# A change to a kernel

A Trainium2 kernel in Tile for eight cores. Each change is traced through the code before it is run; then its result is given, and at the end why.

## The inputs

From the reference program:

~~~python
kernel_name = 'mk_adj_ffn_d1_adj_r2_e4d03a'
~~~

The reference program's inputs, by name, type and shape, before any split over the cores:

~~~text
x: bfloat16 [16, 512, 256]
adj: bfloat16 [16, 512, 512]
L0_gnn_W1: bfloat16 [512, 256]
L0_gnn_b1: bfloat16 [512]
L0_gnn_gamma: bfloat16 [512]
L0_gnn_beta: bfloat16 [512]
L0_gnn_W2: bfloat16 [256, 512]
L0_gnn_b2: bfloat16 [256]
L0_ffn_weight: bfloat16 [256, 256]
~~~

## The kernel

This version passes the check below.

~~~python
import concourse.bass as bass
from concourse import mybir
from concourse.libnrt import PhysicalAddress, get_dma_mask_from_physical, logical_to_physical_core_id
BF = mybir.dt.bfloat16
F32 = mybir.dt.float32
ALU = mybir.AluOpType
ACT = mybir.ActivationFunctionType
AX = mybir.AxisListType
ET = mybir.EngineType
PSUM = bass.MemoryType.PSUM
GROUPS = [list(range(8))]
EPS = 1e-5
FMAX = 448.0
SPLIT = 2.0 ** 20
GRID = 1.5 * 2.0 ** 14
FLT_MIN = 1.1754944e-38
def input_shard_spec():
    ax = ("core_a", "core_b", "hbm")
    return {"x": (ax, None, None), "adj": (ax, None, None)}
def kernel(tc, ins, outs):
    nc = tc.nc
    out = outs[0]
    x, adj = ins["x"], ins["adj"]
    V, A, G, T = nc.vector, nc.scalar, nc.gpsimd, nc.tensor
    with (
        tc.tile_pool(name="const", bufs=1) as cp,
        tc.tile_pool(name="work", bufs=1) as wp,
        tc.tile_pool(name="ps", bufs=6, space=PSUM) as ps,
        tc.tile_pool(name="ps2", bufs=2, space=PSUM) as ps2,
    ):
        def ct(shape, dt, name):
            return cp.tile(shape, dt, name=name)
        def two(shape, dt, name):
            return [wp.tile(shape, dt, name=f"{name}{b}") for b in range(2)]
        def big(shape, dt, name):
            return ps.tile(shape, dt, tag="big", name=name)
        def misc(shape, dt, name):
            return ps2.tile(shape, dt, tag="misc", name=name)
        aT = two([128, 4, 512], BF, "aT")
        x_sb = two([128, 4, 256], BF, "x")
        wf_sb = ct([128, 2, 256], BF, "wf")
        rows = ct([12, 128], BF, "rows")
        b2_bc = ct([128, 256], BF, "b2bc")
        identf = ct([128, 128], F32, "identf")
        ident = ct([128, 128], BF, "ident")
        ones = ct([128, 128], BF, "ones")
        onesf = ct([1, 128], F32, "onesf")
        meanw = ct([128, 128], BF, "meanw")
        epst = ct([128, 1], F32, "epst")
        W1T = ct([128, 2, 512], BF, "W1T")
        W2T = ct([128, 4, 256], BF, "W2T")
        W2g = ct([128, 4, 256], BF, "W2g")
        gw = ct([128, 4, 256], BF, "gw")
        colb = ct([128, 4], BF, "colb")
        cols = ct([128, 12], F32, "cols")
        bW2 = ct([128, 256], F32, "bW2")
        wq = ct([128, 512], BF, "wq")
        osw = ct([128, 1], F32, "osw")
        HT = [[wp.tile([128, 512], BF, name=f"HT{b}{k}") for k in range(4)] for b in range(2)]
        HB = [[wp.tile([128, 512], BF, name=f"HB{b}{k}") for k in range(4)] for b in range(2)]
        S = [[wp.tile([128, 512], BF, name=f"S{b}{k}") for k in range(4)] for b in range(2)]
        uT = [[wp.tile([128, 512], BF, name=f"uT{b}{k}") for k in range(2)] for b in range(2)]
        hT = [[wp.tile([128, 512], BF, name=f"hT{b}{k}") for k in range(4)] for b in range(2)]
        hq = [[wp.tile([128, 512], BF, name=f"hq{b}{k}") for k in range(4)] for b in range(2)]
        xw = [[wp.tile([128, 512], BF, name=f"xw{b}{k}") for k in range(2)] for b in range(2)]
        x1 = [[wp.tile([128, 256], F32, name=f"x1{b}{k}") for k in range(4)] for b in range(2)]
        x2 = [[wp.tile([128, 512], F32, name=f"x2{b}{k}") for k in range(2)] for b in range(2)]
        xn = two([128, 4, 256], BF, "xn")
        xr = two([128, 4, 256], F32, "xr")
        xb = two([128, 4, 256], F32, "xb")
        cnt = two([128, 4], F32, "cnt")
        be = [two([128, 2], F32, f"be{b}") for b in range(2)]
        dr = two([128, 4], F32, "dr")
        Dn = two([128, 4], F32, "Dn")
        Dnb = two([128, 512], F32, "Dnb")
        st1 = two([128, 4, 6], F32, "st1")
        mv1 = two([128, 4, 2], F32, "mv1")
        sd1 = two([128, 4], F32, "sd1")
        rs1 = two([128, 4], F32, "rs1")
        hs = two([128, 4], F32, "hs")
        hv = two([128, 4], F32, "hv")
        sdh = two([128, 4], F32, "sdh")
        rsh = two([128, 4], F32, "rsh")
        Dh = two([128, 4], BF, "Dh")
        s2 = two([128, 4], F32, "s2")
        vs2 = two([128, 4], F32, "vs2")
        sd2 = two([128, 4], F32, "sd2")
        r2 = two([128, 4], F32, "r2")
        nb2 = two([128, 4], F32, "nb2")
        rmax = two([128, 4], F32, "rmax")
        lmx = wp.tile([128, 9], F32, name="lmx")
        eng = {ET.PE, ET.DVE, ET.Activation, ET.Pool, ET.SP}
        def ht_v(b, k):
            V.tensor_scalar(HT[b][k][:], aT[b][:, k, :], 0.0, 0.0, op0=ALU.not_equal, op1=ALU.add, accum_out=cnt[b][:, k:k + 1])
        def be1_v(b, h):
            V.tensor_scalar(be[b][h][:], cnt[b][:, 2 * h:2 * h + 2], 1.0, None, op0=ALU.max)
        def be2_v(b, h):
            V.reciprocal(be[b][h][:], be[b][h][:])
        def hb_g(b, k):
            G.tensor_scalar(HB[b][k][:], HT[b][k][:], be[b][k // 2][:, k % 2:k % 2 + 1], None, op0=ALU.mult)
        def hb_a(b, k):
            A.mul(HB[b][k][:], HT[b][k][:], be[b][k // 2][:, k % 2:k % 2 + 1])
        def hb_v(b, k):
            V.tensor_scalar(HB[b][k][:], HT[b][k][:], be[b][k // 2][:, k % 2:k % 2 + 1], None, op0=ALU.mult)
        pds = [None, None]
        def pd_mm(b):
            pds[b] = misc([128, 4], F32, f"pd{b}")
            for t in range(4):
                for k in range(4):
                    T.matmul(pds[b][:, t:t + 1], HT[b][k][:, t * 128:(t + 1) * 128], aT[b][:, k, 0:1],
                             start=(k == 0), stop=(k == 3))
        def dn1_v(b):
            V.tensor_scalar(dr[b][:], pds[b][:], FLT_MIN, None, op0=ALU.max)
        def dn2_v(b):
            V.reciprocal(dr[b][:], dr[b][:])
        def dn3_v(b):
            V.scalar_tensor_tensor(Dn[b][:], pds[b][:], 0.0, dr[b][:], op0=ALU.is_gt, op1=ALU.mult)
        def dn4_v(b):
            V.tensor_copy(Dh[b][:], Dn[b][:])
        def pb_mm(b):
            pb = big([128, 512], F32, f"pb{b}")
            for t in range(4):
                T.matmul(pb[:, t * 128:(t + 1) * 128], Dh[b][:, t:t + 1].to_broadcast([128, 128]), ident[:], start=True, stop=True)
            A.copy(Dnb[b][:], pb[:])
        pss = [None, None]
        def s_alloc(b):
            pss[b] = [big([128, 512], F32, f"pS{b}{i}") for i in range(4)]
        def s_mm(b, k, last):
            for i in range(4):
                T.matmul(pss[b][i][:, i * 128:], HB[b][k][:, i * 128:(i + 1) * 128], HT[b][k][:, i * 128:], start=(k == 0), stop=last)
        def s_ev(b):
            for i in range(4):
                A.copy(S[b][i][:, i * 128:], pss[b][i][:, i * 128:])
        def s_tr(b):
            p = big([128, 768], BF, f"pST{b}")
            for i in range(3):
                for j in range(i + 1, 4):
                    o = (0, 0, 128, 384)[j] + i * 128
                    T.transpose(p[:, o:o + 128], S[b][i][:, j * 128:(j + 1) * 128], ident[:])
            for j in range(1, 4):
                o = (0, 0, 128, 384)[j]
                A.copy(S[b][j][:, 0:j * 128], p[:, o:o + j * 128])
        def bn_v(b, t):
            V.bn_stats(st1[b][:, t, :], x_sb[b][:, t, :])
        def bna_v(b):
            for t in range(4):
                V.bn_aggr(mv1[b][:, t, :], st1[b][:, t, :])
        def ln1_sd(b):
            A.activation(sd1[b][:], mv1[b][:, :, 1], ACT.Sqrt, bias=epst[:])
        def rs1_v(b):
            V.reciprocal(rs1[b][:], sd1[b][:])
        def xn_v(b, t):
            V.tensor_scalar(xn[b][:, t, :], x_sb[b][:, t, :], mv1[b][:, t, 0:1], rs1[b][:, t:t + 1],
                            op0=ALU.subtract, op1=ALU.mult)
        def residual(b):
            G.tensor_tensor(xr[b][:], xb[b][:], xn[b][:], op=ALU.add)
        def xplus(b):
            G.tensor_tensor(xb[b][:], x_sb[b][:], b2_bc[:].unsqueeze(1).to_broadcast([128, 4, 256]), op=ALU.add)
        pcs = []
        def rows_mm():
            pcs.append(misc([128, 12], BF, "pc"))
            T.transpose(pcs[0][:], rows[:], ident[0:12, 0:12])
        def gw_a():
            for k in range(4):
                A.mul(gw[:, k, :], W2T[:, k, :], cols[:, 4 + k:5 + k])
        pms = []
        def pm_mm():
            pm = big([128, 2, 256], F32, "pm")
            pms.append(pm)
            for k in range(4):
                T.matmul(pm[:, 0, :], meanw[:], gw[:, k, :], start=(k == 0), stop=(k == 3))
            for k in range(4):
                T.matmul(pm[:, 1, :], colb[:, k:k + 1].to_broadcast([128, 128]), W2T[:, k, :], start=(k == 0), stop=(k == 3))
            A.copy(bW2[:], pm[:, 1, :])
        def w2g_v():
            V.tensor_tensor(W2g[:], gw[:], pms[0][:, 0, :].unsqueeze(1).to_broadcast([128, 4, 256]), op=ALU.subtract)
        wm = ct([128, 1], F32, "wm")
        wm1 = ct([1, 1], F32, "wm1")
        ws = ct([128, 1], F32, "ws")
        ws17 = ct([128, 1], F32, "ws17")
        wqc = ct([128, 512], BF, "wqc")
        wqd = ct([128, 512], BF, "wqd")
        wv = ct([128, 512], F32, "wv")
        wm2 = ct([128, 2], F32, "wm2")
        def wffn_a(k):
            V.tensor_reduce(wm2[:, k:k + 1], wf_sb[:, k, :], axis=AX.X, op=ALU.max, apply_absolute_value=True)
        def wffn_b():
            pwf = misc([1, 128], F32, "wfr")
            T.transpose(pwf[:], wm[:], identf[:])
            V.tensor_reduce(wm1[:], pwf[:], axis=AX.X, op=ALU.max)
        def wffn_c():
            pb = misc([128, 1], F32, "wfb")
            T.matmul(pb[:], onesf[:], wm1[:], start=True, stop=True)
            V.tensor_scalar(osw[:], pb[:], 1e-12, 1.0 / FMAX, op0=ALU.max, op1=ALU.mult)
            V.reciprocal(ws[:], osw[:])
        wflat = wf_sb[:].rearrange("p k o -> p (k o)")
        def wffn_d():
            V.tensor_scalar(ws17[:], ws[:], 17.0, None, op0=ALU.mult)
            V.tensor_scalar(osw[:], osw[:], 1.0 / FMAX, None, op0=ALU.mult)
        def wffn_e():
            A.activation(wqc[:], wflat, ACT.Copy, scale=ws17[:])
            A.activation(wv[:], wflat, ACT.Copy, scale=ws[:])
            G.tensor_tensor(wqd[:], wv[:], wqc[:], op=ALU.subtract)
            G.tensor_tensor(wqd[:], wqd[:], wqc[:], op=ALU.add)
        def wffn_f():
            G.tensor_scalar(wq[:], wqd[:], GRID, GRID, op0=ALU.add, op1=ALU.subtract)
        pus = [[None, None], [None, None]]
        def u_mm(b, dt):
            p = big([128, 512], F32, f"pu{b}{dt}")
            pus[b][dt] = p
            for i in range(4):
                T.matmul(p[:], xn[b][:, i, dt * 128:(dt + 1) * 128], S[b][i][:], start=(i == 0), stop=(i == 3))
        def u_v(b, dt):
            V.tensor_tensor(uT[b][dt][:], pus[b][dt][:], Dnb[b][:], op=ALU.mult)
        def conv_h(b, k):
            p = big([128, 512], F32, f"ph{b}{k}")
            for dt in range(2):
                T.matmul(p[:], W1T[:, dt, k * 128:(k + 1) * 128], uT[b][dt][:], start=(dt == 0), stop=(dt == 1))
            A.activation(hT[b][k][:], p[:], ACT.Relu, bias=cols[:, k:k + 1])
        def h_sq(b, k, e):
            e.tensor_tensor(hq[b][k][:], hT[b][k][:], hT[b][k][:], op=ALU.mult)
        pxs = [None, None]
        def x_mm(b, t2):
            p = big([128, 2, 256], F32, f"px{b}{t2}")
            pxs[b] = (pxs[b] or []) + [p]
            for j in range(2):
                t = 2 * t2 + j
                for k in range(4):
                    T.matmul(p[:, j, :], hT[b][k][:, t * 128:(t + 1) * 128], W2g[:, k, :], start=(k == 0), stop=(k == 3))
        psts = [None, None]
        def pst_mm(b):
            psts[b] = misc([128, 4, 2], F32, f"pst{b}")
            for t in range(4):
                for c, src in enumerate((hT, hq)):
                    for k in range(4):
                        T.matmul(psts[b][:, t, c:c + 1], src[b][k][:, t * 128:(t + 1) * 128], meanw[:, 0:1],
                                 start=(k == 0), stop=(k == 3))
        def hs_v(b):
            V.tensor_copy(hs[b][:], psts[b][:, :, 0])
            V.scalar_tensor_tensor(hv[b][:], hs[b][:], -1.0, hs[b][:], op0=ALU.mult, op1=ALU.mult)
            V.scalar_tensor_tensor(hv[b][:], psts[b][:, :, 1], EPS, hv[b][:], op0=ALU.add, op1=ALU.add)
            V.tensor_scalar(hv[b][:], hv[b][:], EPS, None, op0=ALU.max)
        def sdh_a(b):
            A.activation(sdh[b][:], hv[b][:], ACT.Sqrt)
        def rsh_v(b):
            V.reciprocal(rsh[b][:], sdh[b][:])
        def xw_v(b, t):
            V.scalar_tensor_tensor(xw[b][t // 2][:, (t % 2) * 256:(t % 2 + 1) * 256], pxs[b][t // 2][:, t % 2, :],
                                   rsh[b][:, t:t + 1], bW2[:], op0=ALU.mult, op1=ALU.add)
        pys = [None, None]
        def y_mm(b, head):
            pys[b] = [big([128, 2, 256], F32, f"py{b}{t2}") for t2 in range(2)]
            def one(t, i, start, stop):
                T.matmul(pys[b][t // 2][:, t % 2, :], S[b][i][:, t * 128:(t + 1) * 128],
                         xw[b][i // 2][:, (i % 2) * 256:(i % 2 + 1) * 256], start=start, stop=stop)
            for i in range(head):
                for t in range(4):
                    one(t, i, i == 0 and t % 2 == 0, False)
            for t in range(4):
                for i in range(head, 4):
                    one(t, i, i == 0, i == 3 and (head == 0 or t % 2 == 1))
        jks = two([128, 4, 256], F32, "jk")
        def x1_v(b, t):
            V.scalar_tensor_tensor(x1[b][t][:], pys[b][t // 2][:, t % 2, :], Dn[b][:, t:t + 1], xr[b][:, t, :], op0=ALU.mult,
                                   op1=ALU.add, accum_out=s2[b][:, t:t + 1])
        def sq_a(b, t):
            A.activation(jks[b][:, t, :], x1[b][t][:], ACT.Square, bias=s2[b][:, t:t + 1], scale=-256.0,
                         accum_out=vs2[b][:, t:t + 1])
        def rmax_v(b, t, n=1):
            V.tensor_reduce(rmax[b][:, t:t + n], jks[b][:, t:t + n, :], axis=AX.X, op=ALU.max)
        def var_v(b, e=V):
            e.tensor_scalar(vs2[b][:], vs2[b][:], 2.0 ** -24, EPS, op0=ALU.mult, op1=ALU.add)
        def lmx_v(b):
            V.scalar_tensor_tensor(lmx[:, 4 * b:4 * b + 4], rmax[b][:], 2.0 ** -16, r2[b][:], op0=ALU.mult, op1=ALU.mult)
        def r2_v(b):
            V.reciprocal(r2[b][:], vs2[b][:])
        def rs4_v(b):
            V.reciprocal(rs4[b][:], sd2[b][:])
        def sd2_a(b):
            A.activation(sd2[b][:], vs2[b][:], ACT.Sqrt, scale=1.0 / (FMAX * SPLIT) ** 2)
        def nb_v(b):
            V.scalar_tensor_tensor(nb2[b][:], s2[b][:], -1.0 / 256, rs4[b][:], op0=ALU.mult, op1=ALU.mult)
        def x2_a(b, t):
            A.activation(x2[b][t // 2][:, (t % 2) * 256:(t % 2 + 1) * 256], x1[b][t][:], ACT.Identity,
                         bias=nb2[b][:, t:t + 1], scale=rs4[b][:, t:t + 1])
        rs4 = two([128, 4], F32, "rs4")
        mx = wp.tile([16, 1], F32, name="mx")
        mine = wp.tile([16, 1], F32, name="mine")
        junk = ct([128, 1], F32, "junk")
        warm = ct([128, 512], BF, "warm")
        with tc.manual_schedule(engines=eng):
            xv = [x[b].rearrange("(t p) d -> p t d", t=4) for b in range(2)]
            nc.sync.dma_start_transpose(out=aT[0][:, 0:2, :], in_=adj[0][:, 0:256])
            nc.sync.dma_start_transpose(out=aT[0][:, 2:4, :], in_=adj[0][:, 256:512])
            nc.sync.dma_start_transpose(out=aT[1][:], in_=adj[1])
            nc.sync.dma_start(out=x_sb[0][:], in_=xv[0])
            nc.sync.dma_start_transpose(out=W1T[:], in_=ins["L0_gnn_W1"][:, :])
            nc.sync.dma_start_transpose(out=W2T[:], in_=ins["L0_gnn_W2"][:, :])
            nc.sync.dma_start(out=x_sb[1][:], in_=xv[1])
            nc.sync.dma_start(out=b2_bc[:], in_=ins["L0_gnn_b2"][:].unsqueeze(0).to_broadcast([128, 256]))
            nc.sync.dma_start(out=wf_sb[:], in_=ins["L0_ffn_weight"].rearrange("(k p) d -> p k d", p=128))
            G.memset(ident[:], 0.0)
            G.affine_select(out=ident[:], in_=ident[:], compare_op=ALU.not_equal, fill=1.0, base=0,
                            pattern=[[-1, 128]], channel_multiplier=1)
            V.memset(epst[:], EPS)
            V.memset(warm[:], 0.0)
            V.memset(ones[:], 1.0)
            V.memset(meanw[:], 1.0 / 512.0)
            V.memset(onesf[:], 1.0)
            V.memset(lmx[:, 8:9], 1e-24)
            A.activation(junk[:], epst[:], ACT.Sqrt)
            for j, n in enumerate(["L0_gnn_b1", "L0_gnn_gamma", "L0_gnn_beta"]):
                nc.scalar.dma_start(out=rows[4 * j:4 * j + 4, :], in_=ins[n][:].rearrange("(k p) -> k p", p=128))
            V.tensor_copy(identf[:], ident[:])
            pwarm = big([128, 512], F32, "pwarm")
            for _ in range(8):
                T.matmul(pwarm[:], warm[:, 0:128], warm[:], start=True, stop=True)
            ht_v(0, 0)
            ht_v(0, 1)
            be1_v(0, 0)
            be2_v(0, 0)
            hb_a(0, 1)
            hb_v(0, 0)
            ht_v(0, 2)
            ht_v(0, 3)
            be1_v(0, 1)
            be2_v(0, 1)
            hb_a(0, 3)
            hb_v(0, 2)
            s_alloc(0)
            for k in range(4):
                s_mm(0, k, k == 3)
            s_ev(0)
            pd_mm(0)
            rows_mm()
            ht_v(1, 0)
            ht_v(1, 1)
            ht_v(1, 2)
            be1_v(1, 0)
            ht_v(1, 3)
            be2_v(1, 0)
            hb_a(1, 1)
            be1_v(1, 1)
            hb_v(1, 0)
            be2_v(1, 1)
            hb_a(1, 3)
            dn1_v(0)
            hb_v(1, 2)
            dn2_v(0)
            bn_v(0, 0)
            dn3_v(0)
            bn_v(0, 1)
            dn4_v(0)
            bn_v(0, 2)
            bn_v(0, 3)
            bna_v(0)
            s_alloc(1)
            s_mm(1, 0, False)
            s_tr(0)
            s_mm(1, 2, False)
            s_mm(1, 1, False)
            ln1_sd(0)
            pb_mm(0)
            s_mm(1, 3, True)
            s_ev(1)
            V.tensor_copy(cols[:], pcs[0][:])
            gw_a()
            xplus(0)
            rs1_v(0)
            for t in range(4):
                xn_v(0, t)
            residual(0)
            xplus(1)
            V.tensor_copy(colb[:], cols[:, 8:12])
            bn_v(1, 0)
            u_mm(0, 0)
            pd_mm(1)
            s_tr(1)
            wffn_a(0)
            u_v(0, 0)
            u_mm(0, 1)
            bn_v(1, 1)
            wffn_a(1)
            u_v(0, 1)
            V.tensor_tensor(wm[:], wm2[:, 0:1], wm2[:, 1:2], op=ALU.max)
            bn_v(1, 2)
            bn_v(1, 3)
            bna_v(1)
            ln1_sd(1)
            dn1_v(1)
            pm_mm()
            dn2_v(1)
            conv_h(0, 0)
            wffn_b()
            for k in range(1, 4):
                conv_h(0, k)
            dn3_v(1)
            rs1_v(1)
            dn4_v(1)
            pb_mm(1)
            for t in range(4):
                xn_v(1, t)
            w2g_v()
            h_sq(0, 0, G)
            h_sq(0, 1, V)
            h_sq(0, 2, G)
            h_sq(0, 3, V)
            wffn_c()
            wffn_d()
            residual(1)
            wffn_e()
            u_mm(1, 0)
            u_v(1, 0)
            u_mm(1, 1)
            u_v(1, 1)
            x_mm(0, 0)
            pst_mm(0)
            x_mm(0, 1)
            hs_v(0)
            sdh_a(0)
            rsh_v(0)
            for t in range(4):
                xw_v(0, t)
            conv_h(1, 0)
            conv_h(1, 1)
            conv_h(1, 2)
            conv_h(1, 3)
            h_sq(1, 0, G)
            h_sq(1, 1, V)
            h_sq(1, 2, G)
            h_sq(1, 3, V)
            wffn_f()
            y_mm(0, 0)
            pst_mm(1)
            x_mm(1, 0)
            x_mm(1, 1)
            for t in range(4):
                x1_v(0, t)
            sq_a(0, 0)
            sq_a(0, 1)
            sq_a(0, 2)
            rmax_v(0, 0)
            hs_v(1)
            sdh_a(1)
            sq_a(0, 3)
            rmax_v(0, 1)
            rsh_v(1)
            var_v(0, G)
            sd2_a(0)
            for t in range(4):
                xw_v(1, t)
                (r2_v, rs4_v, nb_v, lambda b: None)[t](0)
            y_mm(1, 2)
            rmax_v(0, 2, 2)
            lmx_v(0)
            for t in range(4):
                x1_v(1, t)
                sq_a(1, t)
            rmax_v(1, 0)
            rmax_v(1, 1)
            rmax_v(1, 2)
            x2_a(0, 0)
            var_v(1)
            rmax_v(1, 3)
            r2_v(1)
            sd2_a(1)
            lmx_v(1)
            x2_a(0, 1)
            pr = misc([16, 128], F32, "lar")
            T.transpose(pr[0:9, :], lmx[:], identf[:])
            rs4_v(1)
            V.tensor_reduce(mx[0:9, :], pr[0:9, :], axis=AX.X, op=ALU.max)
            A.activation(mine[0:9, :], mx[0:9, :], ACT.Sqrt)
            nb_v(1)
            x2_a(0, 2)
            x2_a(0, 3)
            for t in range(4):
                V.tensor_scalar(x2[1][t // 2][:, (t % 2) * 256:(t % 2 + 1) * 256], x1[1][t][:], rs4[1][:, t:t + 1],
                                nb2[1][:, t:t + 1], op0=ALU.mult, op1=ALU.add)
            xT = [None] * 4
            xt0 = wp.tile([128, 512], F32, name="xt0")
            def x_tr(h):
                xT[h] = big([128, 512], F32, f"xT{h}")
                for j in range(4):
                    T.transpose(xT[h][:, j * 128:(j + 1) * 128], x2[h // 2][h % 2][:, j * 128:(j + 1) * 128], identf[:])
            x_tr(0)
            A.copy(xt0[:], xT[0][:])
            xT[0] = xt0
        every = wp.tile([1, 72], F32, name="every")
        with tc.collective(replica_groups=GROUPS, shared_outs=[every[:]], sems=1) as cc:
            (recv,) = cc.sems
            inc = cc.remote_dma_broadcast_einops(every[:], mine[0:9, :], remote_sem=recv, repeat="R p f -> S f (R p)")
            cc.wait_inc(recv, inc, acquire=[every[:]])
        CH = [(t, 1) for t in range(8)]
        NC = len(CH)
        res = [wp.tile([128, n * 256], BF, name=f"res{c}") for c, (_, n) in enumerate(CH)]
        land = [wp.tile([128, 7, n * 256], BF, name=f"land{c}") for c, (_, n) in enumerate(CH)]
        outv = out.rearrange("(r b) (t p) d -> b t p r d", b=2, t=4)
        def oview(c, r0, r1):
            return outv[c // 4, c % 4][:, r0:r1, :]
        am = wp.tile([128, 1], F32, name="am")
        sc = wp.tile([128, 1], F32, name="sc")
        osc = wp.tile([128, 1], F32, name="osc")
        with tc.collective(replica_groups=GROUPS, shared_outs=[l[:] for l in land], sems=NC) as cc:
            with tc.manual_schedule(engines={ET.PE, ET.DVE, ET.Activation}):
                pa = misc([128, 72], F32, "pa")
                T.matmul(pa[:], onesf[:], every[:], start=True, stop=True)
                x_tr(1)
                x_tr(2)
                V.tensor_reduce(am[:], pa[:], axis=AX.X, op=ALU.max)
                V.reciprocal(sc[:], am[:])
                scd = wp.tile([128, 1], F32, name="scd")
                tb = [wp.tile([128, 512], F32, name=f"tb{h}") for h in range(4)]
                xv2 = [wp.tile([128, 512], F32, name=f"xv{h}") for h in range(4)]
                xa = [wp.tile([128, 256], F32, name=f"xa{c}") for c in range(NC)]
                qT = [wp.tile([128, 256], BF, name=f"qT{c}") for c in range(NC)]
                pf = [None] * NC
                def half(tiles, c):
                    return tiles[c // 2][:, (c % 2) * 256:(c % 2 + 1) * 256]
                def mag(c, n=1):
                    A.activation(tb[c // 2][:, (c % 2) * 256:(c % 2 + n) * 256], xT[c // 2][:, (c % 2) * 256:(c % 2 + n) * 256],
                                 ACT.Abs, scale=sc[:])
                def val(c, n=1):
                    A.activation(xv2[c // 2][:, (c % 2) * 256:(c % 2 + n) * 256], xT[c // 2][:, (c % 2) * 256:(c % 2 + n) * 256],
                                 ACT.Copy, scale=scd[:])
                def up(c, d0=0, d1=256):
                    V.scalar_tensor_tensor(xa[c][:, d0:d1], half(tb, c)[:, d0:d1], GRID, half(xv2, c)[:, d0:d1], op0=ALU.max, op1=ALU.add)
                def down(c, d0=0, d1=256):
                    V.scalar_tensor_tensor(qT[c][:, d0:d1], half(tb, c)[:, d0:d1], GRID, xa[c][:, d0:d1], op0=ALU.max, op1=ALU.subtract)
                def mm(c):
                    pf[c] = big([128, 256], F32, f"pf{c}")
                    for dt in range(2):
                        T.matmul(pf[c][:], qT[c][:, dt * 128:(dt + 1) * 128], wq[:, dt * 256:(dt + 1) * 256], start=(dt == 0), stop=(dt == 1))
                def fin(c):
                    V.scalar_tensor_tensor(res[c][:], pf[c][:], osc[:], x1[c // 4][c % 4][:], op0=ALU.mult, op1=ALU.add)
                for d in (0, 128):
                    A.activation(tb[0][:, d:d + 128], xT[0][:, d:d + 128], ACT.Abs, scale=sc[:])
                V.tensor_scalar(xv2[0][:, 0:256], xT[0][:, 0:256], sc[:], 1.0 / SPLIT, op0=ALU.mult, op1=ALU.mult)
                V.tensor_scalar(scd[:], sc[:], 1.0 / SPLIT, None, op0=ALU.mult)
                mag(1)
                val(1)
                up(0, 0, 128)
                up(0, 128, 256)
                down(0, 0, 128)
                down(0, 128, 256)
                V.scalar_tensor_tensor(osc[:], am[:], -1.0, osw[:], op0=ALU.mult, op1=ALU.mult)
                mm(0)
                x_tr(3)
                for h in range(1, 4):
                    mag(2 * h, 2)
                    val(2 * h, 2)
                for c in range(1, NC):
                    up(c)
                    fin(c - 1)
                    down(c)
                    mm(c)
                fin(NC - 1)
            for arm in tc.SwitchCoreId([ET.Pool, ET.SP], n=128):
                me = arm.logical % 8
                base = arm.logical - me
                dst = logical_to_physical_core_id(base, arm.node_id_4)
                if me == 0:
                    total = sum(bin(get_dma_mask_from_physical(
                        logical_to_physical_core_id(base + r, arm.node_id_4), dst)).count("1") for r in range(1, 8))
                    cc.wait_entry_barrier(synchronizes=[l[:] for l in land])
                    def own(c):
                        nc.sync.dma_start(out=oview(c, 0, 1)[:, 0, :], in_=res[c][:])
                    own(0)
                    own(1)
                    for c in range(NC):
                        cc.wait_inc(cc.sems[c], total, acquire=[land[c][:]])
                        nc.sync.dma_start(out=oview(c, 1, 8), in_=land[c][:])
                        if 1 < c + 1 < NC:
                            own(c + 1)
                else:
                    for c in range(NC):
                        pa = PhysicalAddress.from_phys(dst, node_id=arm.node_id_4)
                        cc.remote_dma(land[c][:, me - 1, :], res[c][:], remote_sem=cc.sems[c], pid=pa.pnc,
                                      routing_id=pa.rid,
                                      dma_engine_mask=get_dma_mask_from_physical(arm.pa.phys, dst))
~~~

## The check

Each version is built for the chip and then run in the instruction-level simulator with its race detector on. The run must end, and the outputs must be finite and agree with the reference within bounds. A version can fail by a data race, a semaphore race, a deadlock, NaN or inf, wrong values, a read of memory that it has not written, or a refusal by the build. The simulator fills memory that was never written with NaN and refuses most reads of bytes that still belong to an earlier tile. Tile gives a tile its slot at its first write; tiles of one tag take their slots in the order in which the code first writes them, while other ready work may be reordered; a deadlock over slots is found when the kernel is built.

## Change 1, to the kernel above

~~~diff
--- before.py
+++ after.py
@@ -49,7 +49,7 @@
         epst = ct([128, 1], F32, "epst")
         W1T = ct([128, 2, 512], BF, "W1T")
         W2T = ct([128, 4, 256], BF, "W2T")
-        W2g = ct([128, 4, 256], BF, "W2g")
+        W2g = ct([128, 4, 257], BF, "W2g")
         gw = ct([128, 4, 256], BF, "gw")
         colb = ct([128, 4], BF, "colb")
         cols = ct([128, 12], F32, "cols")
@@ -173,7 +173,7 @@
                 T.matmul(pm[:, 1, :], colb[:, k:k + 1].to_broadcast([128, 128]), W2T[:, k, :], start=(k == 0), stop=(k == 3))
             A.copy(bW2[:], pm[:, 1, :])
         def w2g_v():
-            V.tensor_tensor(W2g[:], gw[:], pms[0][:, 0, :].unsqueeze(1).to_broadcast([128, 4, 256]), op=ALU.subtract)
+            V.tensor_tensor(W2g[:, :, 0:256], gw[:], pms[0][:, 0, :].unsqueeze(1).to_broadcast([128, 4, 256]), op=ALU.subtract)
         wm = ct([128, 1], F32, "wm")
         wm1 = ct([1, 1], F32, "wm1")
         ws = ct([128, 1], F32, "ws")
@@ -221,22 +221,38 @@
             e.tensor_tensor(hq[b][k][:], hT[b][k][:], hT[b][k][:], op=ALU.mult)
         pxs = [None, None]
         def x_mm(b, t2):
+            if b == 0:
+                pxs[0] = pxs[0] or []
+                for t in (2 * t2, 2 * t2 + 1):
+                    p = big([128, 257], F32, f"px0{t}")
+                    pxs[0].append(p)
+                    for k in range(4):
+                        T.matmul(p[:], hT[0][k][:, t * 128:(t + 1) * 128], W2g[:, k, :], start=(k == 0), stop=(k == 3))
+                return
             p = big([128, 2, 256], F32, f"px{b}{t2}")
             pxs[b] = (pxs[b] or []) + [p]
             for j in range(2):
                 t = 2 * t2 + j
                 for k in range(4):
-                    T.matmul(p[:, j, :], hT[b][k][:, t * 128:(t + 1) * 128], W2g[:, k, :], start=(k == 0), stop=(k == 3))
+                    T.matmul(p[:, j, :], hT[b][k][:, t * 128:(t + 1) * 128], W2g[:, k, 0:256], start=(k == 0), stop=(k == 3))
+        def x_ps(b, t):
+            return pxs[0][t][:, 0:256] if b == 0 else pxs[1][t // 2][:, t % 2, :]
         psts = [None, None]
         def pst_mm(b):
             psts[b] = misc([128, 4, 2], F32, f"pst{b}")
             for t in range(4):
                 for c, src in enumerate((hT, hq)):
+                    if b == 0 and c == 0:
+                        continue
                     for k in range(4):
                         T.matmul(psts[b][:, t, c:c + 1], src[b][k][:, t * 128:(t + 1) * 128], meanw[:, 0:1],
                                  start=(k == 0), stop=(k == 3))
         def hs_v(b):
-            V.tensor_copy(hs[b][:], psts[b][:, :, 0])
+            if b == 0:
+                for t in range(4):
+                    V.tensor_copy(hs[0][:, t:t + 1], pxs[0][t][:, 256:257])
+            else:
+                V.tensor_copy(hs[b][:], psts[b][:, :, 0])
             V.scalar_tensor_tensor(hv[b][:], hs[b][:], -1.0, hs[b][:], op0=ALU.mult, op1=ALU.mult)
             V.scalar_tensor_tensor(hv[b][:], psts[b][:, :, 1], EPS, hv[b][:], op0=ALU.add, op1=ALU.add)
             V.tensor_scalar(hv[b][:], hv[b][:], EPS, None, op0=ALU.max)
@@ -245,7 +261,7 @@
         def rsh_v(b):
             V.reciprocal(rsh[b][:], sdh[b][:])
         def xw_v(b, t):
-            V.scalar_tensor_tensor(xw[b][t // 2][:, (t % 2) * 256:(t % 2 + 1) * 256], pxs[b][t // 2][:, t % 2, :],
+            V.scalar_tensor_tensor(xw[b][t // 2][:, (t % 2) * 256:(t % 2 + 1) * 256], x_ps(b, t),
                                    rsh[b][:, t:t + 1], bW2[:], op0=ALU.mult, op1=ALU.add)
         pys = [None, None]
         def y_mm(b, head):
@@ -266,6 +282,13 @@
         def sq_a(b, t):
             A.activation(jks[b][:, t, :], x1[b][t][:], ACT.Square, bias=s2[b][:, t:t + 1], scale=-256.0,
                          accum_out=vs2[b][:, t:t + 1])
+        fold1 = two([128, 4, 128], F32, "fold1")
+        fold2 = two([128, 4, 64], F32, "fold2")
+        def fold_g(b, t, n):
+            G.tensor_tensor(fold1[b][:, t:t + n, :], jks[b][:, t:t + n, 0:128], jks[b][:, t:t + n, 128:256], op=ALU.max)
+            G.tensor_tensor(fold2[b][:, t:t + n, :], fold1[b][:, t:t + n, 0:64], fold1[b][:, t:t + n, 64:128], op=ALU.max)
+        def rfold_v(b, t, n):
+            V.tensor_reduce(rmax[b][:, t:t + n], fold2[b][:, t:t + n, :], axis=AX.X, op=ALU.max)
         def rmax_v(b, t, n=1):
             V.tensor_reduce(rmax[b][:, t:t + n], jks[b][:, t:t + n, :], axis=AX.X, op=ALU.max)
         def var_v(b, e=V):
@@ -292,7 +315,8 @@
             xv = [x[b].rearrange("(t p) d -> p t d", t=4) for b in range(2)]
             nc.sync.dma_start_transpose(out=aT[0][:, 0:2, :], in_=adj[0][:, 0:256])
             nc.sync.dma_start_transpose(out=aT[0][:, 2:4, :], in_=adj[0][:, 256:512])
-            nc.sync.dma_start_transpose(out=aT[1][:], in_=adj[1])
+            nc.sync.dma_start_transpose(out=aT[1][:, 0:2, :], in_=adj[1][:, 0:256])
+            nc.sync.dma_start_transpose(out=aT[1][:, 2:4, :], in_=adj[1][:, 256:512])
             nc.sync.dma_start(out=x_sb[0][:], in_=xv[0])
             nc.sync.dma_start_transpose(out=W1T[:], in_=ins["L0_gnn_W1"][:, :])
             nc.sync.dma_start_transpose(out=W2T[:], in_=ins["L0_gnn_W2"][:, :])
@@ -307,6 +331,7 @@
             V.memset(ones[:], 1.0)
             V.memset(meanw[:], 1.0 / 512.0)
             V.memset(onesf[:], 1.0)
+            V.memset(W2g[:, :, 256:257], 1.0 / 512.0)
             V.memset(lmx[:, 8:9], 1e-24)
             A.activation(junk[:], epst[:], ACT.Sqrt)
             for j, n in enumerate(["L0_gnn_b1", "L0_gnn_gamma", "L0_gnn_beta"]):
@@ -439,30 +464,33 @@
             sq_a(0, 0)
             sq_a(0, 1)
             sq_a(0, 2)
-            rmax_v(0, 0)
             hs_v(1)
             sdh_a(1)
             sq_a(0, 3)
-            rmax_v(0, 1)
             rsh_v(1)
             var_v(0, G)
+            fold_g(0, 0, 4)
             sd2_a(0)
-            for t in range(4):
-                xw_v(1, t)
-                (r2_v, rs4_v, nb_v, lambda b: None)[t](0)
+            xw_v(1, 0)
+            xw_v(1, 1)
+            r2_v(0)
+            xw_v(1, 2)
+            rs4_v(0)
+            xw_v(1, 3)
+            nb_v(0)
             y_mm(1, 2)
-            rmax_v(0, 2, 2)
-            lmx_v(0)
             for t in range(4):
                 x1_v(1, t)
                 sq_a(1, t)
-            rmax_v(1, 0)
-            rmax_v(1, 1)
+            fold_g(1, 0, 2)
+            rfold_v(0, 0, 4)
             rmax_v(1, 2)
+            lmx_v(0)
+            rfold_v(1, 0, 2)
+            var_v(1)
+            r2_v(1)
+            rmax_v(1, 3)
             x2_a(0, 0)
-            var_v(1)
-            rmax_v(1, 3)
-            r2_v(1)
             sd2_a(1)
             lmx_v(1)
             x2_a(0, 1)
~~~

### Trace

1. The hunks, in order.
 - `W2g` becomes `[128, 4, 257]` bf16; `w2g_v` writes `[:, :, 0:256]`.
 - `x_mm(0, ·)` fills four `[128, 257]` fp32 "big" tiles, two per call, in place of two `[128, 2, 256]` tiles; `x_mm(1, ·)` reads `W2g[:, k, 0:256]`.
 - `pst_mm(0)` skips column 0; `hs_v(0)` copies column 256 of four px tiles; `xw_v` reads through `x_ps`.
 - New `fold1`, `fold2`, `fold_g` on G, `rfold_v` on V.
 - The transposing load of `aT[1]` is split in two.
 - A V memset fills column 256 of `W2g`.
 - The tail of batches 0 and 1 is reordered, and most `rmax_v` calls give way to folds.

2. `W2g` bytes. Is every byte of the 257-wide moving operand written first? `V.memset(W2g[:, :, 256:257], 1.0 / 512.0)` writes `[128, 4, 1]`, and `w2g_v` writes the other 256 columns of each k. Both are V instructions in code before `x_mm(0, 0)`, under the name the matmul reads. k=3 spans elements 771 to 1027 of 1028. Its byte offset, 1542, is a multiple of 2; the Trainium skill's SBUF page asks only element-size alignment. Nothing is unwritten.

3. Operands of `w2g_v`: the output is `[128, 4, 256]` with row step 257, `gw` is in SBUF, and `pms[0]` is the one PSUM input. The shapes agree. It is legal.

4. The px tiles. 257 fp32 take 1028 bytes, inside a 2048-byte bank, and 257 output columns are under 512. Each tile has one group, start at k=0 and stop at k=3, so no second start can clear a partial sum. First trip: `pxs[0]` goes from None to `[]`, then px00 and px01 are appended; the second call keeps that list and adds px02 and px03. `x_ps(0, 3)` is `pxs[0][3][:, 0:256]`. Batch 1 still has two tiles with `[t // 2][:, t % 2, :]`. The indices hold.

5. Value of the mean. Column 256 is the sum over k and p of hT times 1/512, which is what the removed `meanw[:, 0:1]` groups computed; 1/512 is exact in bf16. `hs[0][:, t:t+1]` gets it for t = 0..3, all four columns, before `hv` reads `hs`. `psts[0][:, :, 0]` stays unwritten, so does anyone read it? `hs_v(0)` reads only `psts[b][:, :, 1]`, which is written for every t by c=1. For b=1 both columns are still written. No NaN comes from there.

6. Slots of "big", six of them. Two extra tiles enter a fixed order: could PE wait on something behind itself? First-write order is ph00..ph03, pb1, pu10, pu11, px00..px03, ph10..ph13, py00, py01, px10, px11, py10, py11, xT0, and so on. Taken cyclically:
 - px00, px01, px02 follow ph01, ph02, ph03, freed by the Relu on A; px03 follows pb1, freed by `A.copy(Dnb...)`. All are earlier in A's order.
 - ph10, ph11 follow pu10, pu11, freed by `u_v(1, ·)`, before `hs_v(0)` on V.
 - ph12, ph13 follow px00, px01, freed by `xw_v(0, 0)` and `xw_v(0, 1)`. These need `rsh_v(0)`, hence `sdh_a(0)`, which sits on A before `conv_h(1, 0)`'s Relu, and `hs_v(0)`, which needs px03 and pst0, both before `conv_h(1, ·)` on PE. No path goes back to ph12.
 - py00, py01 follow px02, px03, freed by `xw_v(0, 2)` and `xw_v(0, 3)`, on V before `h_sq(1, 1)`.
 - px10, px11 follow ph10, ph11 and py10, py11 follow ph12, ph13, all freed by A.

7. Late slots, shifted by two. xT0 and xT1 follow py00 and py01, freed by `x1_v(0, ·)`. xT2 and pf0 follow px10 and px11, freed by `xw_v(1, ·)`. xT3 and pf1 follow py10 and py11, freed by `x1_v(1, ·)`. pf2 follows xT0, freed by `A.copy(xt0...)`. pf3 and pf4 follow xT1 and xT2, freed by `mag`/`val` on A, which come in h order and wait on no pf. pf5 follows pf0, freed by `fin(0)`, on V well ahead. pf6 follows xT3, freed by `val(6, 2)`. pf7 follows pf1, freed by `fin(1)`. No cycle of slots.

8. Folds. `fold_g(0, 0, 4)` takes max of `jks[0][:, 0:4, 0:128]` and `[..., 128:256]` into `[128, 4, 128]`, then 64 and 64 into `[128, 4, 64]`; `rfold_v(0, 0, 4)` reduces to `rmax[0][:, 0:4]`. That is max over all 256. For b=1, n=2 covers t=0,1, and `rmax_v(1, 2)` and `rmax_v(1, 3)` cover the rest, all before `lmx_v(1)`. `fold1[1]` and `fold2[1]` rows 2 and 3 are neither written nor read. Operands are fp32 in SBUF; G touches no PSUM. The second fold reads the first one's output on the same partitions, which the skill's GPSIMD page gives to the same core, and Tile adds the tracked dependency.

9. Could the reordered tail hang? G runs `var_v(0, G)`, then `fold_g(0, ·)`, after `sq_a(0, 3)` on A. A reaches `sq_a(0, 3)` after `sdh_a(1)`, which needs `hs_v(1)`, on V before any fold read. `sd2_a(0)` needs only `var_v(0, G)`. `fold_g(1, 0, 2)` needs `sq_a(1, 0)` and `sq_a(1, 1)`, hence `x1_v(1, ·)`, which stand on V before `rfold_v(0, 0, 4)`. Then `var_v(1)`, `r2_v(1)`, `rmax_v(1, 3)` and `lmx_v(1)` follow on V; `lmx_v(0)` finds `rmax[0]` and `r2[0]` written. `sd2_a(1)` follows `var_v(1)`; `x2_a(0, 0)` has `rs4[0]` and `nb2[0]`. The chain is acyclic, and `jks` has no later writer.

10. Transposes: `aT[1][:, 0:2, :]` from columns 0:256 and `[:, 2:4, :]` from 256:512 fill all four blocks with disjoint halves. Both are issued from SP, one descriptor stream, so the two-stream corruption does not arise.

11. Space: the folds add 2·2048 + 2·1024 = 6144 bytes. Const tiles come to about 19 KiB. Work tiles: about 108 KiB through `jk`, then 2 for `xt0`, 4 for `res`, 28 for `land`, 28 for tb, xv, xa and qT, 6 for the folds, about 2 for small ones. That makes about 197 KiB against 208, clear by about 10.

12. Weighing: no fault was met. The riskiest new access is the read of `pxs[0][t][:, 256:257]` together with the four live px banks; `V.memset(W2g[:, :, 256:257], 1.0 / 512.0)` closes the value and `xw_v(0, ·)`, placed ahead of `h_sq(1, ·)`, closes the slots. The forecast is a pass.

Verdict before the run: it passes the check (chance of passing: 89 in 100).

### Result

The version was refused by the build.

~~~text
AssertionError: tensor_tensor on nc.gpsimd: max with in0 dt.float32, in1 dt.float32 and out dt.float32 has no Pool-engine datapath: with a floating-point out the Pool engine runs only pow, or add, subtract and mult on floating-point inputs (neuron-cc: NCC_IBIR766 "the Pool engine only supports pow/add/subtract/mult for float TensorTensor", or NCC_IXCG966 / NCC_IXCG083 when in0 is a 32- or 64-bit integer); use nc.vector.tensor_tensor
~~~

## Trying a fix

The message refuses a `tensor_tensor` on `nc.gpsimd` whose op is max, with `in0`, `in1` and out all float32: with a floating-point out, Pool has only pow, add, subtract and mult. `G` is `nc.gpsimd`, and the change's new `fold_g` issues two such max instructions, from `jks` into `fold1` and from `fold1` into `fold2`. The first call, `fold_g(0, 0, 4)`, meets the refusal. The other G `tensor_tensor` ops are add, subtract and mult. Both fold lines need an engine with a float max, and the message names `nc.vector.tensor_tensor`. Exchanging `G` for `V` in both lines keeps the fold tree, its shapes, the shorter `rfold_v` reduction and both call sites. Changing only the first line would leave the second to the same refusal.

~~~diff
--- before.py
+++ after.py
@@ -286,6 +286,6 @@
         fold2 = two([128, 4, 64], F32, "fold2")
         def fold_g(b, t, n):
-            G.tensor_tensor(fold1[b][:, t:t + n, :], jks[b][:, t:t + n, 0:128], jks[b][:, t:t + n, 128:256], op=ALU.max)
-            G.tensor_tensor(fold2[b][:, t:t + n, :], fold1[b][:, t:t + n, 0:64], fold1[b][:, t:t + n, 64:128], op=ALU.max)
+            V.tensor_tensor(fold1[b][:, t:t + n, :], jks[b][:, t:t + n, 0:128], jks[b][:, t:t + n, 128:256], op=ALU.max)
+            V.tensor_tensor(fold2[b][:, t:t + n, :], fold1[b][:, t:t + n, 0:64], fold1[b][:, t:t + n, 64:128], op=ALU.max)
         def rfold_v(b, t, n):
             V.tensor_reduce(rmax[b][:, t:t + n], fold2[b][:, t:t + n, :], axis=AX.X, op=ALU.max)
~~~

No max is left on Pool. The new risk is order on V: `fold_g(0, 0, 4)` waits for `sq_a(0, 3)`, which on A follows `sdh_a(1)`, whose source `hs_v(1)` is earlier on V. `fold_g(1, 0, 2)` waits for squares fed by `x1_v(1, ·)`, also earlier, so neither wait closes a cycle. Space stays near 197 of 208 KiB. A second fault in the 257-column tiles could still be hidden, but a pass is likely. Chance of passing: 88 in 100.

The patched version passed the check.

The pass confirms that both folds build on V and that the 257-column tiles and the reordered tail hold in the check; the patched version was not run on a chip. The patch cures the fault for the check. It gives up the fold's place on Pool. Dropping the folds and using `rmax_v(0, 0, 4)`, `rmax_v(1, 0)` and `rmax_v(1, 1)` in place of the `rfold_v` calls was another possible mend. Neither edited line was tested alone.

## Why change 1 failed

The rule comes from the build's message: the Pool engine's datapath limits which operators a two-tensor instruction with a floating-point output may use, and comparison for the larger value is outside that set. The operator and dtypes decide the case; order of events plays no part. Before the change these maxima were formed by `rmax_v`, a `V.tensor_reduce` over `jks`, so no such operator reached Pool.

On a chip. The build refuses this version, so no program exists and nothing reaches a chip.

The trace in hindsight. Step 8 went wrong. It let `fold_g` through on "Operands are fp32 in SBUF; G touches no PSUM", which is true and checks memory and dtype, but it never asked whether G can do `max` at all. Step 12 carried that gap into its forecast of a pass. The printed code gave a hint: every other G `tensor_tensor` uses `ALU.add`, `ALU.subtract` or `ALU.mult`, and the elementwise `max` of two tensors in the `wm` line runs on V. The exact list of allowed operators stands only in the message. The engine-selection table of the Trainium skill's GPSIMD page names max on a tile as VectorE work, for speed rather than legality.

The slot reasoning of steps 6 and 7 was not reached by the first result; the patched version, which leaves those tiles and their order as they were, passed. Step 9's conclusion that the tail does not hang held with the folds on V. Its order with the folds on G was never run.

To carry over. When a change moves an elementwise operation to the Pool engine, check the ALU operator together with the input and output dtypes: by the message, a float-output `tensor_tensor` there may use only pow, or add, subtract or mult on floating-point inputs, so `max` is refused even with every operand in SBUF.
